# Stage B: double-buffered contraction weights `awc`, with per-image refills moved from GpSimd to VectorE and the first mode load issued earlier

A Trainium2 kernel in raw Bass, reviewed for correctness before it was run.

## The reference

~~~python
import numpy as np
import jax
import jax.numpy as jnp
def _softmax(x, axis=-1):
    return jax.nn.softmax(x, axis=axis)
def _gelu(x):
    return jax.nn.gelu(x, approximate=True)
def _silu(x):
    return jax.nn.silu(x)
def _sigmoid(x):
    return jax.nn.sigmoid(x)
def _layernorm(x, axis=-1, eps=1e-5):
    m = jnp.mean(x, axis=axis, keepdims=True)
    v = jnp.var(x, axis=axis, keepdims=True)
    return (x - m) / jnp.sqrt(v + eps)
def _scatter_add(tgt, idx, src, axis=0):
    return tgt.at[idx].add(src)
def _segment_sum(src, seg, n):
    return jax.ops.segment_sum(src, seg, n)
kernel_name = 'mk_conv_preact_d2_conv_nchw64_956b12'
def setup_inputs(seed: int = 0):
    np.random.seed(seed)
    _w = jnp.asarray
    def _rec_inputs():
        import jax
        import jax.numpy as jnp
        _gk = jax.random.key(seed)
        x = -7.109e-05 + 0.9999 * jax.random.normal(jax.random.fold_in(_gk, 1), (16, 64, 256, 256), jnp.float32)
        return x
    x = _rec_inputs()
    def _L0_conv_setup():
        import jax, jax.numpy as jnp
        import numpy as np
        N_HEADS = 4
        key = jax.random.key(seed)
        k1, k2, k3 = jax.random.split(key, 3)
        x = jax.random.normal(k1, (16, 64, 256, 256), dtype=jnp.float32)
        weight_re = jax.random.normal(k2, (4, 16, 16, 32, 17), dtype=jnp.float32) * 0.01
        weight_im = jax.random.normal(k3, (4, 16, 16, 32, 17), dtype=jnp.float32) * 0.01
        bias = jnp.zeros((64, 1, 1), dtype=jnp.float32)
        return {'x': x, 'weight_re': weight_re, 'weight_im': weight_im, 'bias': bias}
    _L0_conv_all = _L0_conv_setup()
    _L0_conv_in = {k: v for k, v in _L0_conv_all.items() if k in ('weight_re', 'weight_im', 'bias', )}
    del _L0_conv_all
    def _L1_conv_setup():
        import jax, jax.numpy as jnp
        import numpy as np
        B, C, H, W = (64, 64, 64, 64)
        EPS = 1e-05
        key = jax.random.key(seed)
        k1, k2 = jax.random.split(key)
        xs = 0.5 * jax.random.normal(k1, (B, C - 1, H, W), dtype=jnp.float32)
        x0 = jnp.sqrt(1.0 + jnp.sum(xs * xs, axis=1, keepdims=True))
        x = jnp.concatenate([x0, xs], axis=1)
        gamma = 0.5 + jax.random.uniform(k2, (C - 1,), dtype=jnp.float32)
        beta = 0.05 * jax.random.normal(jax.random.fold_in(key, 7), (C - 1,), dtype=jnp.float32)
        return {'x': x, 'gamma': gamma, 'beta': beta}
    _L1_conv_all = _L1_conv_setup()
    _L1_conv_in = {k: v for k, v in _L1_conv_all.items() if k in ('gamma', 'beta', )}
    del _L1_conv_all
    return {
        "x": x,
        "L0_conv_weight_re": _L0_conv_in["weight_re"],
        "L0_conv_weight_im": _L0_conv_in["weight_im"],
        "L0_conv_bias": _L0_conv_in["bias"],
        "L1_conv_gamma": _L1_conv_in["gamma"],
        "L1_conv_beta": _L1_conv_in["beta"],
    }
def reference(x, L0_conv_weight_re, L0_conv_weight_im, L0_conv_bias, L1_conv_gamma, L1_conv_beta):
    import jax
    import jax.numpy as jnp
    def _L0_conv_ref(x, weight_re, weight_im, bias):
        import jax, jax.numpy as jnp
        import numpy as np
        N_HEADS = 4
        B, C, H, W = x.shape
        weight = weight_re + 1j * weight_im
        n_heads = weight.shape[0]
        head_in = C // n_heads
        head_out = weight.shape[2]
        x_freq = jnp.fft.rfft2(x, axes=(-2, -1))
        fH, fW = (x_freq.shape[-2], x_freq.shape[-1])
        m_x = min(weight.shape[-2], fH)
        m_y = min(weight.shape[-1], fW)
        xf = x_freq.reshape(B, n_heads, head_in, fH, fW)
        core = jnp.einsum('bhixy,hioxy->bhoxy', xf[:, :, :, :m_x, :m_y], weight[:, :, :, :m_x, :m_y])
        out_freq = jnp.zeros((B, n_heads, head_out, fH, fW), dtype=core.dtype)
        out_freq = out_freq.at[:, :, :, :m_x, :m_y].set(core)
        out_freq = out_freq.reshape(B, n_heads * head_out, fH, fW)
        x_out = jnp.fft.irfft2(out_freq, s=(H, W), axes=(-2, -1))
        return x_out + bias
    def _L1_conv_ref(x, gamma, beta):
        import jax, jax.numpy as jnp
        import numpy as np
        B, C, H, W = (64, 64, 64, 64)
        EPS = 1e-05
        Bn, Cn, Hn, Wn = x.shape
        xf = x.transpose(0, 2, 3, 1).reshape(-1, Cn)
        m = jnp.mean(xf, axis=0)
        mm = m[0] * m[0] - jnp.sum(m[1:] * m[1:])
        mu = m / jnp.sqrt(jnp.maximum(mm, EPS))
        alpha = xf[:, 0] * mu[0] - xf[:, 1:] @ mu[1:]
        alpha = jnp.maximum(alpha, 1.0 + EPS)
        d = jnp.arccosh(alpha)
        var = jnp.mean(d * d)
        coef = d / jnp.sqrt(alpha * alpha - 1.0)
        v = coef[:, None] * (xf - alpha[:, None] * mu[None, :])
        mu_plus_o = mu.at[0].add(1.0)
        vo = v - (v[:, 0] / (1.0 + mu[0]))[:, None] * mu_plus_o[None, :]
        vs = vo[:, 1:]
        s = gamma[None, :] * vs / (jnp.sqrt(var) + EPS) + beta[None, :]
        t = jnp.sqrt(1.0 + jnp.sum(s * s, axis=1, keepdims=True))
        out = jnp.concatenate([t, s], axis=1)
        return out.reshape(Bn, Hn, Wn, Cn).transpose(0, 3, 1, 2)
    def _gn(v, G=32, eps=1e-5):
        B_, C_, H_, W_ = v.shape
        g = v.reshape(B_, G, C_ // G, H_, W_)
        m = jnp.mean(g, axis=(2, 3, 4), keepdims=True)
        s = jnp.var(g, axis=(2, 3, 4), keepdims=True)
        return ((g - m) / jnp.sqrt(s + eps)).reshape(v.shape)
    def _ln_c(v, eps=1e-6):
        m = jnp.mean(v, axis=1, keepdims=True)
        s = jnp.var(v, axis=1, keepdims=True)
        return (v - m) / jnp.sqrt(s + eps)
    def _ln_t(v, eps=1e-5):
        m = jnp.mean(v, axis=-1, keepdims=True)
        s = jnp.var(v, axis=-1, keepdims=True)
        return (v - m) / jnp.sqrt(s + eps)
    def _to_tokens(v):
        B_, C_, H_, W_ = v.shape
        return v.reshape(B_, C_, H_ * W_).transpose(0, 2, 1)
    def _from_tokens(t, like):
        B_, C_, H_, W_ = like.shape
        return t.transpose(0, 2, 1).reshape(B_, C_, H_, W_)
    x = x + _L0_conv_ref(_gn(x), L0_conv_weight_re, L0_conv_weight_im, L0_conv_bias)
    x = x + _L1_conv_ref(_gn(x), L1_conv_gamma, L1_conv_beta)
    return x
_drawn_inputs = setup_inputs
def setup_inputs(seed=0):
    import zlib
    import numpy as np
    out = dict(_drawn_inputs(seed))
    spreads = {'L0_conv_bias': (0.0, 0.1)}
    factors = {'L0_conv_weight_re': 6.432, 'L0_conv_weight_im': 6.292, 'L1_conv_beta': 2.694}
    for name, (base, spread) in spreads.items():
        noise = np.random.default_rng([zlib.crc32(name.encode()), seed]).standard_normal(out[name].shape)
        drawn = base * np.exp(spread * noise) if base else spread * noise
        out[name] = jnp.asarray(drawn.astype(out[name].dtype))
    for name, factor in factors.items():
        out[name] = (out[name] * factor).astype(out[name].dtype)
    return out
~~~

## The kernel before

This version passed the check below.

Parts that the change does not touch are left out, as marked.

~~~python
import concourse.bass as bass
from concourse import mybir
from contextlib import ExitStack
FP32 = mybir.dt.float32
BF16 = mybir.dt.bfloat16
ALU = mybir.AluOpType
ACT = mybir.ActivationFunctionType
AX_X = mybir.AxisListType.X
C, H, W = 64, 256, 256
N = H * W
HALF = N // 2
HEADS, CI = 4, 16
KX, KY = 32, 17
M2 = 2 * KY
YS = M2 + 3
G = C // 2
GN_EPS = 1e-5
EPS = 1e-5
MAP_AT, MAP_STEP = 4, 5
MAP_PAIRS = ((0, 2, 4), (1, 3), (5,))
def constants():
    import numpy as np
# ... lines 23 to 103 left out
def stage_a(nc, ctx, io, B):
    x, spec, stats, wmix, bias, cst = io["x"], io["spec"], io["stats"], io["wmix"], io["bias"], io["cst"]
    sem = lambda n: ctx.enter_context(nc.semaphore("a_" + n))
    NX = 4
    Q = C // 8
# ... lines 109 to 120 left out
    with ExitStack() as mem:
        sb = lambda n, s, d=FP32: mem.enter_context(nc.sbuf_tensor("a_" + n, s, d))
        ps = lambda n, s: mem.enter_context(nc.psum_tensor("a_" + n, s, FP32))
# ... lines 124 to 154 left out
        def _(sp):
# ... lines 156 to 162 left out
            def load(b, q):
                if not (isinstance(b, int) and 8 * b + q < NX):
                    sp.wait_ge(rows_mm, b * 16 + 2 * (q - NX) + 2)
                    sp.wait_ge(sq_done, b * 32 + 4 * (q - NX + 1))
                for i in range(2):
                    sp.dma_start(xt[q % NX][:, :, i], x_v[b, q, i]).then_inc(x_in[q % NX], 16)
            for q in range(2):
                load(0, q)
# ... lines 171 to 190 left out
        def _(pe):
            def row_dft(b, q):
                pe.wait_ge(x_in[q % NX], b * 64 + (q // NX) * 32 + 32)
                for i in range(2):
                    if not (is_at(b, 0) and q == 0):
# ... lines 196 to 223 left out
            def first_sums(b):
# ... lines 225 to 228 left out
                nc.tensor.matmul(p_sums[:, 0:32], sel[:, 0], sqk[:].rearrange("p q h -> p (q h)"), start=True, stop=True)
                nc.tensor.matmul(p_sums[:, 32:48], sel[:, 1], xm[:, :, 0], start=True, stop=True).then_inc(sums_mm, 1)
            def second_sums(b):
                pe.wait_ge(energy, b + 1)
                if not is_at(b, 0):
                    pe.wait_ge(stat_read, b)
                nc.tensor.matmul(p_stat[:, 0:16], sel[:, 2], sm[:, 8], start=True, stop=True)
                nc.tensor.matmul(p_stat[:, 16:32], sel[:, 1], y[:, :, 0], start=True, stop=True).then_inc(stat_mm, 1)
            def before(b, q, n):
                return (b, q - n) if q >= n else (b - 1, q - n + Q)
# ... lines 239 to 264 left out
        def _(act):
# ... lines 266 to 275 left out
            def copy_tr(b, q):
# ... lines 277 to 279 left out
                if not (is_at(b, 0) and q < 2):
                    act.wait_ge(cols_mm, b * 8 + q - 1)
                nc.scalar.activation(cols[q % 2][1][:], p_tr[1][:], ACT.Copy).then_inc(tr_sb[1], 1)
            def tile(b, q):
                act.wait_ge(x_in[q % NX], b * 64 + (q // NX) * 32 + 32)
                squares(b, q, 0)
                squares(b, q, 1)
# ... lines 287 to 291 left out
                copy_rows(b, q, 1)
            def keep(b):
                act.wait_ge(sq_done, b * 32 + 32)
                if not is_at(b, 0):
# ... lines 296 to 307 left out
        def _(dve):
# ... lines 309 to 311 left out
            V = nc.vector
            def copy_tr(b, q):
                dve.wait_ge(tr_mm, b * 16 + 2 * q + 1)
                if not (is_at(b, 0) and q < 2):
                    dve.wait_ge(cols_mm, b * 8 + q - 1)
                V.tensor_copy(cols[q % 2][0][:], p_tr[0][:]).then_inc(tr_sb[0], 1)
            def copy_cols(b, q):
                dve.wait_ge(cols_mm, b * 8 + q + 1)
# ... lines 320 to 401 left out
            for q in range(Q):
                copy_tr(*((0, q + 1) if q + 1 < Q else (1, 0)))
                copy_cols(0, q)
                if q == 5:
# ... lines 406 to 410 left out
            def entry(b, last=False):
                for q in range(Q):
                    if q and not (last and q + 1 == Q):
                        copy_tr(*((b, q + 1) if q + 1 < Q else (b + 1, 0)))
                    copy_cols(b, q)
                    mix(q, None if is_at(b, 1) or q else (b - 1) * 16)
                finish(b - 1)
                if not last:
# ... lines 419 to 429 left out
            for q in range(Q):
                mix(q, None if q else (B - 1) * 16)
            finish(B - 1)
            second_norm(B - 1)
# ... lines 434 to 436 left out
        def _(pool):
            P = nc.gpsimd
# ... lines 439 to 462 left out
PER_A = 63
TB = 4096
TC = 2048
def stage_b(nc, ctx, io, B, keep):
    x, spec, stats, bias, cst = io["x"], io["spec"], io["stats"], io["bias"], io["cst"]
    sem = lambda n: ctx.enter_context(nc.semaphore("b_" + n))
    NX, T = 4, HALF // TB
    HD = 128
# ... lines 471 to 473 left out
    maps_v = io["maps"].rearrange("b (q g s) (k j n) -> b g j (s k) q n", q=6, g=2, j=4, n=512)
    x_in = [sem(f"x_in{k}") for k in range(NX)]
    c_in, setup, w_ready = sem("c_in"), sem("setup"), sem("w_ready")
    pow_done, mean_ready = sem("pow_done"), sem("mean_ready")
    al_mm, al_read, ls_read, x10_ready = sem("al_mm"), sem("al_read"), sem("ls_read"), sem("x10_ready")
    x0_in, sp_in = sem("x0_in"), sem("sp_in")
    v_ready, z_mm, z_sb, y_mm = sem("v_ready"), sem("z_mm"), sem("z_sb"), sem("y_mm")
# ... lines 481 to 484 left out
    var_in, var_mm, std_ready = sem("var_in"), sem("var_mm"), sem("std_ready")
    uw_ready, uw_out, aw_ready, var_ready = sem("uw_ready"), sem("uw_out"), sem("aw_ready"), sem("var_ready")
    NC_IN = 16 * 16
    with ExitStack() as mem:
        sb = lambda n, s, d=FP32: mem.enter_context(nc.sbuf_tensor("b_" + n, s, d))
        ps = lambda n, s: mem.enter_context(nc.psum_tensor("b_" + n, s, FP32))
        xt = [sb(f"xt{k}", [128, TB]) for k in range(NX)]
        misc = sb("misc", [128, 24])
        ones = sb("ones", [128, 128])
        idft_h = sb("idft_h", [128, H])
        idft_w = sb("idft_w", [YS, W])
        srow = sb("srow", [128, B, 3, C])
        mrow, brow, grow, btrow = sb("mrow", [128, C]), sb("brow", [128, C]), sb("grow", [128, C]), sb("btrow", [128, C])
        msr, gbrow, tmp = sb("msr", [128, C]), sb("gbrow", [128, C]), sb("tmp", [128, C])
        mcol, rcol, mmcol, gb = sb("mcol", [128, 1]), sb("rcol", [128, B]), sb("mmcol", [128, B]), sb("gb", [128, 2])
        minus1 = sb("minus1", [128, 1])
        sc = sb("sc", [128, 16])
        arow, lrow = sb("arow", [128, B, C]), sb("lrow", [128, B, C])
        aw, awc = sb("aw", [128, B, 2, 2]), sb("awc", [128, 2, 47])
        ac, lc, q2, q3, dsum = sb("ac", [128, B]), sb("lc", [128, B]), sb("q2", [128, B]), sb("q3", [128, B]), sb("dsum", [128, B])
        v1, v2 = sb("v1", [128, B, C]), sb("v2", [128, B, C])
        vp = [sb(f"vp{k}", [128, B, C], BF16) for k in range(3)]
        uw = sb("uw", [64, B, C, 3])
        spt = sb("spt", [64, C, YS])
        prod = sb("prod", [64, C, M2])
        vm = sb("vm", [128, 3, M2])
        zs = sb("zs", [M2, 3, H])
        dn = sb("dn", [128, 8, 512])
        x0d, al, t1, t2, w1, w2, dist, beta = (dn[:, k] for k in range(8))
        dmap = sb("dmap", [128, 3, 512])
        coef, lmap, x10 = (dmap[:, k] for k in range(3))
        junk = sb("junk", [128, 512], BF16)
        maps = sb("maps", [128, 6, 512], BF16)
        p_al = [ps(f"p_al{k}", [128, 512]) for k in range(2)]
        p_ls = [ps(f"p_ls{k}", [128, 512]) for k in range(2)]
        p_y = [ps(f"p_y{k}", [128, 512]) for k in range(2)]
        p_z, p_zl = ps("p_z", [128, 512]), ps("p_zl", [128, 512])
        block = mem.enter_context(nc.Block())
        @block.sync
        def _(sp):
# ... lines 525 to 529 left out
            sp.dma_start(misc[:], cst["misc"]).then_inc(c_in, 16)
            sp.dma_start(gb[:], io["gb"]).then_inc(c_in, 16)
            with nc.allow_non_contiguous_dma(reason="a few thousand scalars, one to a partition"):
                for s in range(2):
                    sp.dma_start(mcol[s::2, :], macc.unsqueeze(1)).then_inc(c_in, 16)
                    sp.dma_start(rcol[s::2, :], st_v[:, 0].rearrange("b c -> c b")).then_inc(c_in, 16)
                    sp.dma_start(mmcol[s::2, :], st_v[:, 1].rearrange("b c -> c b")).then_inc(c_in, 16)
            sp.dma_start(srow[:].rearrange("p b s c -> p (b s c)"), row(stats.rearrange("b s h i -> (b s h i)"), B * 3 * C)).then_inc(c_in, 16)
# ... lines 538 to 543 left out
            def load(b, t):
                if not (is_at(b, 0) and t < NX):
                    sp.wait_ge(al_mm, b * T + t - NX + 1)
                sp.dma_start(xt[t % NX][:], x_v[b, t]).then_inc(x_in[t % NX], 16)
            for t in range(T):
                load(0, t)
            with sp.Fori(1, B) as b:
                for t in range(T):
                    load(b, t)
        @block.tensor
        def _(pe):
            def contract(b, t, par):
                pe.wait_ge(x_in[t % NX], b * (16 * T // NX) + (t // NX) * 16 + 16)
                if t == 0 and not (is_at(b, 0) or is_at(b, 1)):
                    pe.wait_ge(al_read, b - 1)
                    pe.wait_ge(ls_read, b - 1)
                for half in range(2):
                    k = 2 * t + half
                    for kind, out in enumerate((p_al[par], p_ls[par])):
                        for j in range(4):
                            at = 2048 * half + 512 * j
                            last = nc.tensor.matmul(out[32 * j:32 * j + 32, :], awc[:, kind, 15 - k:47 - k], xt[t % NX][:, at:at + 512],
                                                    start=(k == 0), stop=False, skip_group_check=True)
                last.then_inc(al_mm, 1)
            def layer_rows(b):
                pe.wait_ge(v_ready, b * 3 + 3)
                if not is_at(b, 0):
                    pe.wait_ge(z_sb, b * 2)
                for q in range(2):
                    nc.tensor.matmul(p_z[0:M2, 256 * q:256 * q + 256], vm[:, q], idft_h[:], start=True, stop=True)
                nc.tensor.matmul(p_zl[0:M2, 0:H], vm[:, 2], idft_h[:], start=True, stop=True).then_inc(z_mm, 1)
            def layer_cols(b, par):
                pe.wait_ge(z_sb, b * 2 + 2)
                if not (is_at(b, 0) or is_at(b, 1)):
                    pe.wait_ge(x10_ready, b - 1)
                for r in range(2):
                    nc.tensor.matmul(p_y[par][:, 256 * r:256 * r + 256], zs[:, 1, HD * r:HD * r + HD], idft_w[0:M2], start=True, stop=True)
                for q, out in ((0, p_al[par]), (2, p_ls[par])):
                    for r in range(2):
                        last = nc.tensor.matmul(out[:, 256 * r:256 * r + 256], zs[:, q, HD * r:HD * r + HD], idft_w[0:M2],
                                                start=False, stop=False, skip_group_check=True)
                last.then_inc(y_mm, 1)
            def entry(b, par):
                pe.wait_ge(w_ready, b + 1)
                for t in range(T):
                    contract(b, t, par)
                    if t == T - 3:
                        layer_rows(b)
                    if t == T - 2:
                        layer_cols(b, par)
            pe.wait_ge(c_in, NC_IN)
            pe.wait_ge(setup, 4)
# ... lines 596 to 600 left out
            pe.wait_ge(var_in, 1)
            nc.tensor.matmul(p_zl[:, 0:1], ones[:], sc[:, 8:9], start=True, stop=True).then_inc(var_mm, 1)
        @block.scalar
        def _(act):
            S = nc.scalar
# ... lines 606 to 611 left out
            def distances(b):
# ... lines 613 to 619 left out
                if not is_at(b, 0):
                    act.wait_ge(dsum_ready, b)
                S.activation(junk[:], dist[:], ACT.Square, accum_out=dsum[:, b:b + 1] if isinstance(b, int) else dsum[:, bass.ds(b, 1)]).then_inc(dsum_ready, 1)
            def repeat_maps(b):
                act.wait_ge(maps_ready, b + 1)
                for j in range(4):
                    at = slice(32 * j, 32 * j + 32)
                    for a in (0, 3):
                        act.dma_start(maps_v[b, 1, j, :, a:a + 2], maps[at, a:a + 2]).then_inc(again_out, 16)
                    act.dma_start(maps_v[b, 1, j, :, 2::3], maps[at, 0::3]).then_inc(again_out, 16)
            def entry(b):
                copy_z(b)
                distances(b)
                repeat_maps(b)
            act.wait_ge(setup, 4)
            entry(0)
            with act.Fori(1, B) as b:
                entry(b)
            act.wait_ge(again_out, B * 192)
        @block.gpsimd
        def _(pool):
            P = nc.gpsimd
            def weights(b):
                if not is_at(b, 0):
                    pool.wait_ge(al_mm, b * T)
                P.tensor_copy(awc[:, :, 15:47:16], aw[:, b]).then_inc(w_ready, 1)
            def load_modes(b):
                if not is_at(b, 0):
                    pool.wait_ge(v_ready, b * 3)
                for k in range(2):
                    pool.dma_start(spt[KX * k:KX * k + KX].rearrange("k (h i) m -> k h (i m)", h=HEADS),
                                   spec[b, k].rearrange("(h k) n -> k h n", h=HEADS)).then_inc(sp_in, 16)
            def store_urows(b):
                pool.wait_ge(v_ready, b * 3 + 3)
                with nc.allow_non_contiguous_dma(reason="three words of each channel"):
                    pool.dma_start(spec[b].rearrange("r (h k) (i m) -> r h k i m", k=KX, m=YS)[:, :, 0, :, M2:YS],
                                   uw[0::32, b].rearrange("r (h i) t -> r h i t", h=HEADS)).then_inc(uw_out, 16)
            def load_dense(b):
                if not is_at(b, 0):
                    pool.wait_ge(x10_ready, b)
                for j in range(4):
                    pool.dma_start(x0d[32 * j:32 * j + 32], x0_v[b, 0, j]).then_inc(x0_in, 16)
            def store_dense(b):
                pool.wait_ge(maps_ready, b + 1)
                for j in range(4):
                    at = slice(32 * j, 32 * j + 32)
                    pool.dma_start(maps_v[b, 0, j], maps[at]).then_inc(maps_out, 16)
                    pool.dma_start(dense_v(io["bmap"])[b, j], beta[at]).then_inc(beta_out, 16)
                pool.dma_start(io["dmap"][b], dmap[:].rearrange("p m n -> p (m n)")).then_inc(dmap_out, 16)
            def entry(b):
                weights(b)
                load_modes(b)
                store_urows(b - 1)
                load_dense(b)
                store_dense(b - 1)
            P.memset(sc[:, 12:13], -0.5).then_inc(setup, 1)
            P.memset(sc[:, 13:14], 0.5).then_inc(setup, 1)
            P.memset(minus1[:], -1.0).then_inc(setup, 1)
            pool.wait_ge(setup, 4)
            pool.wait_ge(mean_ready, 1)
            P.tensor_tensor(sc[:, 3:4], sc[:, 2:3], sc[:, 12:13], ALU.pow).then_inc(pow_done, 1)
            pool.wait_ge(aw_ready, 4)
            weights(0)
            load_modes(0)
            load_dense(0)
            pool.wait_ge(uw_ready, 1)
            entry(1)
            with pool.Fori(2, B) as b:
                entry(b)
            store_urows(B - 1)
            store_dense(B - 1)
            pool.wait_ge(var_ready, 1)
            P.tensor_tensor(sc[:, 10:11], sc[:, 9:10], sc[:, 13:14], ALU.pow).then_inc(std_ready, 1)
            pool.wait_ge(uw_out, B * 16)
            pool.wait_ge(maps_out, B * 64)
            pool.wait_ge(beta_out, B * 64)
            pool.wait_ge(dmap_out, B * 16)
        @block.vector
        def _(dve):
            V = nc.vector
            ch = Chain(dve, chain)
            s1 = lambda k: sc[:, k:k + 1]
# ... lines 702 to 714 left out
            def col(a, b):
                return a[:, b:b + 1] if isinstance(b, int) else a[:, bass.ds(b, 1)]
            def dense(b, par):
                dve.wait_ge(x0_in, b * 64 + 64)
                dve.wait_ge(y_mm, b + 1)
                dve.wait_ge(al_mm, b * T + T)
                if not is_at(b, 0):
                    dve.wait_ge(dmap_out, b * 16)
                    dve.wait_ge(beta_out, b * 64)
                    dve.wait_ge(maps_out, b * 64)
                    dve.wait_ge(again_out, b * 192)
                V.tensor_scalar(al[:], p_al[par][:], col(ac, b), 1.0 + EPS, ALU.add, ALU.max).then_inc(al_read, 1)
                V.scalar_tensor_tensor(out=x10[:], in0=x0d[:], scalar=brow[:, 0:1], in1=p_y[par][:], op0=ALU.add, op1=ALU.add).then_inc(x10_ready, 1)
                dve.wait_ge(al_read, b + 1)
                V.tensor_tensor(t1[:], al[:], al[:], ALU.mult).then_inc(squares_ready, 1)
# ... lines 730 to 733 left out
                ch.step(V.scalar_tensor_tensor(out=beta[:], in0=al[:], scalar=s1(5), in1=coef[:], op0=ALU.mult, op1=ALU.add))
                V.scalar_tensor_tensor(out=lmap[:], in0=beta[:], scalar=s1(7), in1=p_ls[par][:], op0=ALU.mult, op1=ALU.add).then_inc(ls_read, 1)
                dve.wait_ge(ls_read, b + 1)
                ch.inc(V.tensor_scalar(lmap[:], lmap[:], col(lc, b), None, ALU.add))
                dve.wait_ge(roots, b * 2 + 2)
                V.tensor_tensor(t1[:], al[:], w2[:], ALU.add).then_inc(e_ready, 1)
                ch.step(V.reciprocal(t2[:], w1[:]))
                dve.wait_ge(logs, b + 1)
                ch.step(V.tensor_tensor(coef[:], dist[:], t2[:], ALU.mult))
                both = ((coef, 0, w1), (beta, 3, w2))
                for v, k, r in both:
                    ch.inc(V.tensor_copy(maps[:, k], v[:]))
                ch.wait()
                for v, k, r in both:
                    ch.inc(V.tensor_tensor(r[:], v[:], maps[:, k], ALU.subtract))
                ch.wait()
                for v, k, r in both:
                    ch.inc(V.tensor_copy(maps[:, k + 1], r[:]))
                ch.wait()
                ch.inc(V.tensor_tensor(maps[:, 2], w1[:], maps[:, 1], ALU.subtract))
                V.tensor_tensor(maps[:, 5], w2[:], maps[:, 4], ALU.subtract).then_inc(maps_ready, 1)
                ch.wait()
                dve.wait_ge(maps_ready, b + 1)
            def split(v, r):
                ch.step(V.tensor_copy(vp[0][:], v[:]))
                ch.step(V.tensor_tensor(r[:], v[:], vp[0][:], ALU.subtract))
                ch.step(V.tensor_copy(vp[1][:], r[:]))
                ch.step(V.tensor_tensor(vp[2][:], r[:], vp[1][:], ALU.subtract))
            def place(at, add):
                lw = keep["lw"]
                for part in range(3):
                    for s in range(2):
                        mask = misc[:, at + 2 * part + s:at + 2 * part + s + 1]
                        if part or add:
                            ch.inc(V.scalar_tensor_tensor(out=lw[:, :, :, s], in0=vp[part][:], scalar=mask, in1=lw[:, :, :, s], op0=ALU.mult, op1=ALU.add))
                        else:
                            ch.inc(V.tensor_scalar(lw[:, :, :, s], vp[part][:], mask, None, ALU.mult))
                    ch.wait()
            ch.inc(V.memset(awc[:], 0.0))
            ch.inc(V.memset(uw[:], 0.0))
            ch.inc(V.memset(vm[:], 0.0))
            V.memset(idft_h[64:128], 0.0).then_inc(setup, 1)
            dve.wait_ge(c_in, NC_IN)
            ch.inc(V.tensor_scalar(mrow[:], mrow[:], 1.0 / B, None, ALU.mult))
            ch.step(V.tensor_scalar(mcol[:], mcol[:], 1.0 / B, None, ALU.mult))
            ch.step(V.tensor_tensor(msr[:], mrow[:], mrow[:], ALU.mult))
            ch.step(V.tensor_reduce(s1(0), msr[:, 1:C], AX_X, ALU.add))
            ch.step(V.tensor_tensor(s1(1), msr[:, 0:1], s1(0), ALU.subtract))
            V.tensor_scalar(s1(2), s1(1), EPS, None, ALU.max).then_inc(mean_ready, 1)
            ch.inc(V.tensor_scalar(keep["cols"][:, :, 0], rcol[:], gb[:, 0:1], None, ALU.mult))
            ch.inc(V.tensor_scalar(keep["cols"][:, :, 1], mmcol[:], gb[:, 1:2], None, ALU.add))
            ch.inc(V.tensor_tensor(gbrow[:], grow[:], btrow[:], ALU.mult))
            ch.inc(V.tensor_tensor(tmp[:], btrow[:], btrow[:], ALU.mult))
            dve.wait_ge(pow_done, 1)
            ch.inc(V.tensor_scalar(mrow[:], mrow[:], s1(3), None, ALU.mult))
            ch.step(V.scalar_tensor_tensor(out=mcol[:], in0=mcol[:], scalar=s1(3), in1=misc[:, 10:11], op0=ALU.mult, op1=ALU.mult))
            for s in range(2):
                mask = misc[:, 8 + s:9 + s].to_broadcast((128, B))
                V.scalar_tensor_tensor(out=aw[:, :, 0, s], in0=rcol[:], scalar=mcol[:], in1=mask, op0=ALU.mult, op1=ALU.mult).then_inc(aw_ready, 1)
                V.scalar_tensor_tensor(out=aw[:, :, 1, s], in0=keep["cols"][:, :, 0], scalar=gb[:, 1:2], in1=mask, op0=ALU.mult, op1=ALU.mult).then_inc(aw_ready, 1)
            ch.inc(V.tensor_scalar(s1(4), mrow[:, 0:1], 1.0, None, ALU.add))
            ch.inc(V.tensor_reduce(s1(6), tmp[:], AX_X, ALU.add))
            ch.step(V.tensor_scalar(msr[:], mrow[:], -1.0, None, ALU.mult))
            ch.inc(V.reciprocal(s1(5), s1(4)))
            ch.inc(V.tensor_scalar(keep["k"][:, 3:4], s1(6), 1.0, None, ALU.add))
            ch.step(V.tensor_tensor(tmp[:], gbrow[:], msr[:], ALU.mult))
            ch.step(V.tensor_copy(msr[:, 0:1], mrow[:, 0:1]))
            ch.inc(V.tensor_reduce(s1(7), tmp[:], AX_X, ALU.add))
            ch.inc(V.tensor_tensor(arow[:], srow[:, :, 0], over_b(msr[:]), ALU.mult))
            ch.inc(V.tensor_tensor(lrow[:], srow[:, :, 0], over_b(gbrow[:]), ALU.mult))
            ch.step(V.tensor_tensor(v1[:], over_b(brow[:]), srow[:, :, 1], ALU.subtract))
            ch.inc(V.tensor_scalar(q2[:], srow[:, :, 0, 0], s1(5), None, ALU.mult))
            ch.step(V.tensor_tensor(v2[:], v1[:], arow[:], ALU.mult))
            ch.step(V.tensor_reduce(ac[:], v2[:], AX_X, ALU.add))
            ch.inc(V.scalar_tensor_tensor(out=q3[:], in0=srow[:, :, 1, 0], scalar=-1.0, in1=q2[:], op0=ALU.mult, op1=ALU.mult))
            ch.step(V.tensor_tensor(v2[:], v1[:], lrow[:], ALU.mult))
            ch.step(V.tensor_reduce(lc[:], v2[:], AX_X, ALU.add))
            combine(0)
            ch.step(V.tensor_tensor(v2[:], srow[:, :, 2], over_b(mrow[:]), ALU.mult))
            ch.inc(V.tensor_copy(uw[0:1, :, :, 2], v1[0:1]))
            ch.inc(V.tensor_scalar(uw[0:1, :, :, 0], v2[0:1], -1.0, None, ALU.mult))
            ch.inc(V.tensor_copy(uw[32:33, :, :, 0], v2[32:33]))
            ch.step(V.tensor_scalar(uw[32:33, :, :, 1], v2[32:33], -1.0, None, ALU.mult))
            ch.inc(V.memset(s1(14), 0.0))
            V.memset(s1(15), 0.0).then_inc(uw_ready, 1)
            split(v2, v1)
            place(18, False)
            ch.step(V.tensor_tensor(v2[:], srow[:, :, 0], over_b(grow[:]), ALU.mult))
            split(v2, v1)
            place(12, True)
            combine(1)
            dense(0, 0)
            with dve.Fori(2, B - 1, 2) as b:
                ch.loop(b, 2, PER_B)
                combine(b)
                dense(b - 1, 1)
                combine(b + 1)
                dense(b, 0)
                ch.end(B - 2, 2)
            dense(B - 1, 1)
            dve.wait_ge(dsum_ready, B)
            V.tensor_reduce(s1(8), dsum[:], AX_X, ALU.add).then_inc(var_in, 1)
            dve.wait_ge(var_mm, 1)
            V.tensor_scalar(s1(9), p_zl[:, 0:1], 1.0 / (B * N), None, ALU.mult).then_inc(var_ready, 1)
            dve.wait_ge(std_ready, 1)
            ch.step(V.tensor_scalar(keep["k"][:, 1:2], s1(10), EPS, None, ALU.add))
            ch.step(V.reciprocal(keep["k"][:, 0:1], keep["k"][:, 1:2]))
            ch.step(V.tensor_scalar(keep["k"][:, 2:3], keep["k"][:, 0:1], 2.0, None, ALU.mult))
PER_B = 15
def stage_c(nc, ctx, io, B, keep):
    x, spec, cst, out = io["x"], io["spec"], io["cst"], io["out"]
    sem = lambda n: ctx.enter_context(nc.semaphore("c_" + n))
    T = HALF // TC
    CH = T // 2
    GR = 2 * T
    NB = 4
    flat = lambda a: a.rearrange("b c h w -> b (c h w)").rearrange("b (p t n) -> b t p n", p=128, t=T)
# ... lines 851 to 858 left out
    c_in, zeroed, filled = sem("c_in"), sem("zeroed"), sem("filled")
    z_mm, z_sb, w_ready = sem("z_mm"), sem("z_sb"), sem("w_ready")
    u_mm, f_mm, t_mm = sem("u_mm"), sem("f_mm"), sem("t_mm")
    u_done, f_done, sq_done, pp_done, o_done = sem("u_done"), sem("f_done"), sem("sq_done"), sem("pp_done"), sem("o_done")
# ... lines 863 to 865 left out
    with ExitStack() as mem:
        sb = lambda n, s, d=FP32: mem.enter_context(nc.sbuf_tensor("c_" + n, s, d))
        ps = lambda n, s: mem.enter_context(nc.psum_tensor("c_" + n, s, FP32))
        xt = [sb(f"xt{k}", [128, TC]) for k in range(NB)]
        ot = [sb(f"ot{k}", [128, TC]) for k in range(NB)]
        rt = [sb(f"rt{k}", [128, TC], BF16) for k in range(NB)]
# ... lines 872 to 876 left out
        lwc = sb("lwc", [128, 2 * C], BF16)
        cols, idle = sb("cols", [128, 2]), sb("idle", [128, 1])
        dmap = sb("dmap", [128, 3, 512])
        arg, th, o0 = (sb(n, [128, 512]) for n in ("arg", "th", "o0"))
# ... lines 881 to 884 left out
        p_z, p_t = ps("p_z", [128, 512]), ps("p_t", [128, 512])
        kc, kinv, k2, sb2 = (keep["k"][:, n:n + 1] for n in range(4))
        block = mem.enter_context(nc.Block())
        @block.sync
        def _(sp):
            sp = Sync(sp, c_in)
            def load_x(b, t):
                if not (is_at(b, 0) and t < NB):
                    sp.wait_ge(f_done, b * GR + 2 * (t - NB) + 2)
                    sp.wait_ge(sq_done, b * GR + 2 * (t - NB) + 2)
                sp.dma_start(xt[t % NB][:], x_v[b, t % T] if t < T else x_v[b + 1, t - T]).then_inc(x_in[t % NB], 16)
            def load_maps(b, t):
                if not (is_at(b, 0) and t < NB):
# ... lines 898 to 901 left out
                sp.dma_start(r[MAP_AT:MAP_AT + 24 * MAP_STEP:MAP_STEP], maps_v[b, t]).then_inc(r_in[t % NB], 16)
                for at in range(2):
                    sp.dma_start(m[64 * at + M2:64 * at + M2 + 2].rearrange("p (n r) -> p n r", n=2), bmap_v[b, t, at]).then_inc(r_in[t % NB], 16)
            def store(b, t):
                if t < 0:
                    b, t = b - 1, t + T
                sp.wait_ge(o_done, b * GR + 2 * t + 2)
                sp.dma_start(o_v[b, t], ot[t % NB][:]).then_inc(o_out[t % NB], 16)
            def load_modes(b, half):
                for k in range(2):
                    sp.dma_start(ys[KX * k:KX * k + KX, 32 * half:32 * half + 32].rearrange("k (h i) m -> k h (i m)", h=2),
# ... lines 913 to 923 left out
            def entry(b, last=False):
                for t in range(T):
# ... lines 926 to 934 left out
                    if not last:
                        if t in (5, 9):
                            half = (t - 5) // 4
                            sp.wait_ge(z_mm, b * 16 + 12 + 4 * half)
                            load_modes(b + 1, half)
            sp.wait_ge(zeroed, 2 * NB + 2)
            for half in range(2):
                load_modes(0, half)
            sp.dma_start(idft[0:64].rearrange("p a b c -> p (a b c)"), cst["idft_c"]).then_inc(c_in, 16)
            sp.dma_start(misc[:], cst["misc"]).then_inc(c_in, 16)
            for m in mv:
                for at in range(2):
                    sp.dma_start(m[64 * at:64 * at + 48].rearrange("p (r w) -> p r w", w=W), cst["idft_w"].unsqueeze(1).to_broadcast((48, 4, W))).then_inc(c_in, 16)
            for t in range(2):
                load_x(0, t)
# ... lines 950 to 959 left out
            sp.wait_ge(o0_out, B * 64)
        @block.tensor
        def _(pe):
            def modes_part(chunk, part):
                for c in range(8):
                    for at in range(2):
                        last = nc.tensor.matmul(p_z[64 * at:64 * at + YS, 64 * c:64 * c + 64], ys[:, 8 * part + c], idft[:, chunk, at], start=True, stop=True)
                last.then_inc(z_mm, 1)
            def first_layer(b, t, n):
# ... lines 969 to 975 left out
                for r in range(2):
                    for at in range(2):
                        i = 4 * (t % CH) + 2 * n + r
                        last = nc.tensor.matmul(p_u[:, 512 * at + W * r:512 * at + W * r + W], zc[t // CH][64 * at:64 * at + 64, i],
                                                mv[t % NB][64 * at:64 * at + 64, W * (2 * n + r):W * (2 * n + r) + W], start=True, stop=True)
                last.then_inc(u_mm, 1)
            def factors(b, t, n):
                g = b * GR + 2 * t + n
                if t == 0 and n == 0:
                    pe.wait_ge(w_ready, b + 1)
                if not (is_at(b, 0) and t == 0 and n == 0):
                    pe.wait_ge(f_done, g)
                    pe.wait_ge(pp_done, g)
                for k in range(2):
                    for at, p in ((0, p_f), (64, p_p)):
                        c = 1024 * n + 512 * k
                        last = nc.tensor.matmul(p[:, 512 * k:512 * k + 512], lwc[at:at + 64], rt[t % NB][at:at + 64, c:c + 512], start=True, stop=True)
                last.then_inc(f_mm, 1)
            def sums(b, t):
# ... lines 995 to 999 left out
                for j in range(4):
                    last = nc.tensor.matmul(p_t[32 * j:32 * j + 32, :], hw[:, 15 - t:47 - t], sq[t % 2][:, 512 * j:512 * j + 512],
                                            start=(t == 0), stop=(t == T - 1), skip_group_check=True)
                last.then_inc(t_mm, 1)
# ... lines 1004 to 1021 left out
            for part in range(8):
# ... lines 1023 to 1026 left out
                for c in range(8):
                    for at in range(2):
                        ins = nc.tensor.matmul(p_z[64 * at:64 * at + YS, 64 * c:64 * c + 64], ys[:, 8 * part + c], idft[:, 0, at], start=True, stop=True)
                ins.then_inc(z_mm, 1)
# ... lines 1031 to 1036 left out
        def _(act):
            S = nc.scalar
# ... lines 1039 to 1042 left out
            def shift(b, t, n):
# ... lines 1044 to 1047 left out
                if t == 0 and n == 0:
                    act.wait_ge(cols_ready, b + 1)
                S.activation(pp[n][:], p_p[:], ACT.Identity, bias=cols[:, 1:2]).then_inc(pp_done, 1)
            def square(b, t, n):
                g = b * GR + 2 * t + n
                act.wait_ge(u_done, g + 1)
                if n == 0 and not (is_at(b, 0) and t < 2):
                    act.wait_ge(t_mm, b * T + t - 1)
                S.activation(sq[t % 2][:, 1024 * n:1024 * n + 1024], xt[t % NB][:, 1024 * n:1024 * n + 1024], ACT.Square, scale=cols[:, 0:1]).then_inc(sq_done, 1)
            def root(b):
                act.wait_ge(arg_ready, b + 1)
                if not is_at(b, 0):
                    act.wait_ge(o0_ready, b)
                S.activation(th[:], arg[:], ACT.Sqrt).then_inc(th_ready, 1)
            def weights(b):
                S.activation(lwc[:], keep["lw"][:, b].rearrange("p c s -> p (c s)"), ACT.Copy).then_inc(w_ready, 1)
            def columns(b):
                if not is_at(b, 0):
                    act.wait_ge(pp_done, b * GR)
                    act.wait_ge(sq_done, b * GR)
                    S.activation(idle[:], idle[:], ACT.Copy).then_inc(cols_free, 1)
                S.activation(cols[:], keep["cols"][:, b], ACT.Copy).then_inc(cols_ready, 1)
            def entry(b, last=False):
                for t in range(T):
# ... lines 1072 to 1095 left out
        def _(dve):
            V = nc.vector
# ... lines 1098 to 1105 left out
            def scale(b, t, n):
# ... lines 1107 to 1111 left out
                dve.wait_ge(u_done, g + 1)
                V.scalar_tensor_tensor(out=ot[t % NB][:, at], in0=p_f[:], scalar=kinv, in1=xt[t % NB][:, at], op0=ALU.add, op1=ALU.mult).then_inc(f_done, 1)
            def channel_0(b):
                dve.wait_ge(dn_in, b * 16 + 16)
# ... lines 1116 to 1150 left out
        def _(pool):
            P = nc.gpsimd
# ... lines 1153 to 1173 left out
PER_C = 2
def program(nc, args, B):
    io = dict(args)
    dram = lambda n, s, d=FP32: nc.dram_tensor(n, s, d, kind="Internal").ap()
    with ExitStack() as ctx:
# ... lines 1179 to 1185 left out
        with ExitStack() as kept:
            sb = lambda n, s, d=FP32: kept.enter_context(nc.sbuf_tensor("keep_" + n, s, d))
# ... lines 1188 to 1202 left out
def build(nc, arrays):
    aps = {}
    for name, a in arrays.items():
        aps[name] = nc.dram_tensor(f"in_{name}", a.shape, FP32, kind="ExternalInput").ap()
    B = arrays["x"].shape[0]
    io = {k: aps[k] for k in ("x", "wmix", "bias", "gamma", "beta", "gb")}
    io["cst"] = aps
    io["out"] = nc.dram_tensor("out", arrays["x"].shape, FP32, kind="ExternalOutput").ap()
# ... lines 1211 to 1220 left out
~~~

## The change

The stationary weights of stage B's contraction get one buffer per image parity, so TensorE can start the next image without waiting for a single `awc` to be drained and refilled. GpSimd fills the buffers for images 0 and 1. VectorE then refills a parity right after the `dense` step that has already waited for that parity's matmuls. GpSimd's loop loses its `al_mm` wait, `load_modes(0)` is issued at the start, and `aw` gets two zero rows so the last refill stays in bounds.

~~~diff
--- before.py
+++ after.py
@@ -499,9 +499,9 @@
         mcol, rcol, mmcol, gb = sb("mcol", [128, 1]), sb("rcol", [128, B]), sb("mmcol", [128, B]), sb("gb", [128, 2])
         minus1 = sb("minus1", [128, 1])
         sc = sb("sc", [128, 16])
         arow, lrow = sb("arow", [128, B, C]), sb("lrow", [128, B, C])
-        aw, awc = sb("aw", [128, B, 2, 2]), sb("awc", [128, 2, 47])
+        aw, awc = sb("aw", [128, B + 2, 2, 2]), sb("awc", [128, 2, 2, 47])
         ac, lc, q2, q3, dsum = sb("ac", [128, B]), sb("lc", [128, B]), sb("q2", [128, B]), sb("q3", [128, B]), sb("dsum", [128, B])
         v1, v2 = sb("v1", [128, B, C]), sb("v2", [128, B, C])
         vp = [sb(f"vp{k}", [128, B, C], BF16) for k in range(3)]
         uw = sb("uw", [64, B, C, 3])
@@ -561,9 +561,9 @@
                     k = 2 * t + half
                     for kind, out in enumerate((p_al[par], p_ls[par])):
                         for j in range(4):
                             at = 2048 * half + 512 * j
-                            last = nc.tensor.matmul(out[32 * j:32 * j + 32, :], awc[:, kind, 15 - k:47 - k], xt[t % NX][:, at:at + 512],
+                            last = nc.tensor.matmul(out[32 * j:32 * j + 32, :], awc[:, par, kind, 15 - k:47 - k], xt[t % NX][:, at:at + 512],
                                                     start=(k == 0), stop=False, skip_group_check=True)
                 last.then_inc(al_mm, 1)
             def layer_rows(b):
                 pe.wait_ge(v_ready, b * 3 + 3)
@@ -638,12 +638,8 @@
             act.wait_ge(again_out, B * 192)
         @block.gpsimd
         def _(pool):
             P = nc.gpsimd
-            def weights(b):
-                if not is_at(b, 0):
-                    pool.wait_ge(al_mm, b * T)
-                P.tensor_copy(awc[:, :, 15:47:16], aw[:, b]).then_inc(w_ready, 1)
             def load_modes(b):
                 if not is_at(b, 0):
                     pool.wait_ge(v_ready, b * 3)
                 for k in range(2):
@@ -666,22 +662,22 @@
                     pool.dma_start(maps_v[b, 0, j], maps[at]).then_inc(maps_out, 16)
                     pool.dma_start(dense_v(io["bmap"])[b, j], beta[at]).then_inc(beta_out, 16)
                 pool.dma_start(io["dmap"][b], dmap[:].rearrange("p m n -> p (m n)")).then_inc(dmap_out, 16)
             def entry(b):
-                weights(b)
                 load_modes(b)
                 store_urows(b - 1)
                 load_dense(b)
                 store_dense(b - 1)
             P.memset(sc[:, 12:13], -0.5).then_inc(setup, 1)
             P.memset(sc[:, 13:14], 0.5).then_inc(setup, 1)
             P.memset(minus1[:], -1.0).then_inc(setup, 1)
+            load_modes(0)
             pool.wait_ge(setup, 4)
             pool.wait_ge(mean_ready, 1)
             P.tensor_tensor(sc[:, 3:4], sc[:, 2:3], sc[:, 12:13], ALU.pow).then_inc(pow_done, 1)
             pool.wait_ge(aw_ready, 4)
-            weights(0)
-            load_modes(0)
+            for b in range(2):
+                P.tensor_copy(awc[:, b, :, 15:47:16], aw[:, b]).then_inc(w_ready, 1)
             load_dense(0)
             pool.wait_ge(uw_ready, 1)
             entry(1)
             with pool.Fori(2, B) as b:
@@ -753,8 +749,10 @@
                 ch.inc(V.tensor_tensor(maps[:, 2], w1[:], maps[:, 1], ALU.subtract))
                 V.tensor_tensor(maps[:, 5], w2[:], maps[:, 4], ALU.subtract).then_inc(maps_ready, 1)
                 ch.wait()
                 dve.wait_ge(maps_ready, b + 1)
+            def weights(b, par):
+                V.tensor_copy(awc[:, par, :, 15:47:16], aw[:, b] if isinstance(b, int) else aw[:, bass.ds(b, 1)].squeeze(1)).then_inc(w_ready, 1)
             def split(v, r):
                 ch.step(V.tensor_copy(vp[0][:], v[:]))
                 ch.step(V.tensor_tensor(r[:], v[:], vp[0][:], ALU.subtract))
                 ch.step(V.tensor_copy(vp[1][:], r[:]))
@@ -769,8 +767,9 @@
                         else:
                             ch.inc(V.tensor_scalar(lw[:, :, :, s], vp[part][:], mask, None, ALU.mult))
                     ch.wait()
             ch.inc(V.memset(awc[:], 0.0))
+            ch.inc(V.memset(aw[:, B:B + 2], 0.0))
             ch.inc(V.memset(uw[:], 0.0))
             ch.inc(V.memset(vm[:], 0.0))
             V.memset(idft_h[64:128], 0.0).then_inc(setup, 1)
             dve.wait_ge(c_in, NC_IN)
@@ -788,10 +787,10 @@
             ch.inc(V.tensor_scalar(mrow[:], mrow[:], s1(3), None, ALU.mult))
             ch.step(V.scalar_tensor_tensor(out=mcol[:], in0=mcol[:], scalar=s1(3), in1=misc[:, 10:11], op0=ALU.mult, op1=ALU.mult))
             for s in range(2):
                 mask = misc[:, 8 + s:9 + s].to_broadcast((128, B))
-                V.scalar_tensor_tensor(out=aw[:, :, 0, s], in0=rcol[:], scalar=mcol[:], in1=mask, op0=ALU.mult, op1=ALU.mult).then_inc(aw_ready, 1)
-                V.scalar_tensor_tensor(out=aw[:, :, 1, s], in0=keep["cols"][:, :, 0], scalar=gb[:, 1:2], in1=mask, op0=ALU.mult, op1=ALU.mult).then_inc(aw_ready, 1)
+                V.scalar_tensor_tensor(out=aw[:, 0:B, 0, s], in0=rcol[:], scalar=mcol[:], in1=mask, op0=ALU.mult, op1=ALU.mult).then_inc(aw_ready, 1)
+                V.scalar_tensor_tensor(out=aw[:, 0:B, 1, s], in0=keep["cols"][:, :, 0], scalar=gb[:, 1:2], in1=mask, op0=ALU.mult, op1=ALU.mult).then_inc(aw_ready, 1)
             ch.inc(V.tensor_scalar(s1(4), mrow[:, 0:1], 1.0, None, ALU.add))
             ch.inc(V.tensor_reduce(s1(6), tmp[:], AX_X, ALU.add))
             ch.step(V.tensor_scalar(msr[:], mrow[:], -1.0, None, ALU.mult))
             ch.inc(V.reciprocal(s1(5), s1(4)))
@@ -822,14 +821,18 @@
             split(v2, v1)
             place(12, True)
             combine(1)
             dense(0, 0)
+            dve.wait_ge(aw_ready, 4)
+            weights(2, 0)
             with dve.Fori(2, B - 1, 2) as b:
                 ch.loop(b, 2, PER_B)
                 combine(b)
                 dense(b - 1, 1)
+                weights(b + 1, 1)
                 combine(b + 1)
                 dense(b, 0)
+                weights(b + 2, 0)
                 ch.end(B - 2, 2)
             dense(B - 1, 1)
             dve.wait_ge(dsum_ready, B)
             V.tensor_reduce(s1(8), dsum[:], AX_X, ALU.add).then_inc(var_in, 1)
~~~

## The check

The check is the build for the chip, then a run in the instruction-level simulator with its race detector on. The run must end, and the outputs must be finite and agree with the reference within bounds. The ways it can end:

A. it passes
B. a data race: two accesses to the same memory (SBUF, PSUM or DRAM) that nothing orders, a PSUM bank conflict among them
C. a semaphore race: a wait that different increments can meet, or an increment or clear that is not ordered with a wait and can change what the wait sees
D. deadlock or hang: instructions wait on each other for ever, whether the build finds the cycle, the simulator stops, or the run times out
E. NaN or inf turns up in an output or on the way
F. wrong values: finite, but they differ from the reference by more than the check allows
G. a read of memory that was never written or still holds another tile's data, or an access out of bounds
H. the build refuses the kernel: no space, an operand or instruction that the hardware rules do not allow, or a check of the builder such as low-precision accumulation
I. the chip stops the program with an error

## The review, before the run

B = 16 and T = 32768 / 4096 = 8.

**awc reuse, TensorE reads against VectorE writes.** `weights(b + 2, 0)` follows `dense(b, 0)`, which ran `dve.wait_ge(al_mm, b * T + T)`. All eight `contract(b)` groups are therefore done before parity 0 is rewritten. `weights(b + 1, 1)` after `dense(b - 1, 1)` works the same way. VectorE's parity matches the `par` that `dense` uses. Parity 0 covers words 0–93 and parity 1 covers 94–187, so a refill never touches the half being read. Safe.

**Successive VectorE writes of one parity.** `weights(b)` raises `w_ready`, `contract(b)` raises `al_mm`, and `dense(b)` waits before `weights(b + 2)`. Ordered.

**aw.** `dve.wait_ge(aw_ready, 4)` covers the four producers. The new memset of rows 16 and 17 is on the chain, and later chain waits cover it. The last trip has b = 14, so `weights(16, 0)` reads row 16 of 18, and nobody uses the result. `PER_B` is unaffected, because the refills increment `w_ready` and not the chain.

**Initial memset of awc.** GpSimd waits for `setup` 4 and then `mean_ready` before its copies. Both come from later VectorE instructions. Safe.

**Counts.** `w_ready` receives 2 from GpSimd, 1 before the loop and 14 inside it, for 17 in all. TensorE needs at most 16.

**Deadlock.** `entry(b)` needs `weights(b)`, which follows `dense(b - 2)`. From TensorE that `dense` needs only entry b−2, and `combine(b - 1)` comes earlier on VectorE. `contract` already waits for `al_read` and `ls_read` of that same `dense`. No cycle.

**Moved load_modes(0).** It writes only `spt`, and it reads `spec` from the previous stage, as SP does with `stats` at the block's start. Later calls keep `v_ready, b * 3`. Removing GpSimd's `al_mm` wait exposes nothing else: `load_dense` waits for `x10_ready` and `store_dense` for `maps_ready`.

**Shapes and space.** `15:47:16` selects 2 columns, so both sides are [128, 2, 2]. The growth is about 400 bytes per partition. `squeeze(1)` after a dynamic slice is a small build risk.

**w_ready has two producers: the least trusted place.** Before the change GpSimd made every increment. Now P1 and P2 come from GpSimd (`for b in range(2): P.tensor_copy(...).then_inc(w_ready, 1)`), and D1 comes from VectorE's `weights(2, 0)`. TensorE waits for 1, then 2, then 3.

Entry 0 needs only P1. It raises `al_mm` to 8 and `y_mm` to 1, which lets `dense(0, 0)` finish and D1 fire. Nothing on that path waits for P2. TensorE's wait for 2 in entry 1 can then be met by P1 + P2 or by P1 + D1. In the second case `contract(1)` reads `awc[:, 1]` while GpSimd's copy is not known to be complete.

The only link from P2 to D1 is GpSimd's issue order. `load_dense(0)` follows the copies, and `dense(0)` waits for `x0_in` 64. Those DMAs do not wait for the copy's completion. The Trainium skill's GPSIMD Engine Reference says completion gates whatever waits on the instruction's semaphore and does not hold back the next Pool instruction. `combine(1)` presumably also waits for `load_modes(1)`, but that is the same kind of link.

The kernel treats issue order as insufficient elsewhere. ScalarE waits for its own `dsum_ready` before rewriting `junk`, and stage A gives `tr_sb[0]` and `tr_sb[1]` to separate engines. `setup` also mixes engines, but every visible wait on it asks for the full 4.

In time P2 will almost certainly land long before D1, so values would be right. The question is whether the detector accepts issue order as ordering. A separate semaphore for GpSimd's two fills, or a VectorE wait for `w_ready` 2 before `weights(2, 0)`, would close it.

**Numerics.** The weights are the same values, copied in fp32. Unchanged.

Chances: A 0.37, B 0.07, C 0.46, D 0.02, E 0.01, F 0.02, G 0.01, H 0.03, I 0.01.

Forecast: C

## The result

The version failed with a semaphore race.

~~~text
SemaphoreRace: DVE (I-3676) increments semaphore 139:b_w_ready from 2 to 3 and is not ordered after PE (I-2735)'s wait for it >= 2, which can be met by Pool (I-3365) (incremented it to 2) and also by this update: on hardware the wait may pass after either.
~~~

## The repair

A later version passed the same check. Against the failing version:

~~~diff
--- before.py
+++ after.py
@@ -467,19 +467,19 @@
     x, spec, stats, bias, cst = io["x"], io["spec"], io["stats"], io["bias"], io["cst"]
     sem = lambda n: ctx.enter_context(nc.semaphore("b_" + n))
     NX, T = 4, HALF // TB
     HD = 128
     x_v = x.rearrange("b c h w -> b (c h w)").rearrange("b (p t n) -> b t p n", p=128, t=T)
     x0_v = x.rearrange("b c (q j r) w -> b c j q (r w)", j=4, r=2)
     dense_v = lambda a: a.rearrange("b s (k j n) -> b j (s k) n", j=4, n=512)
     maps_v = io["maps"].rearrange("b (q g s) (k j n) -> b g j (s k) q n", q=6, g=2, j=4, n=512)
     x_in = [sem(f"x_in{k}") for k in range(NX)]
-    c_in, setup, w_ready = sem("c_in"), sem("setup"), sem("w_ready")
+    c_in, setup, w_ready = sem("c_in"), sem("setup"), [sem(f"w_ready{k}") for k in range(2)]
     pow_done, mean_ready = sem("pow_done"), sem("mean_ready")
     al_mm, al_read, ls_read, x10_ready = sem("al_mm"), sem("al_read"), sem("ls_read"), sem("x10_ready")
     x0_in, sp_in = sem("x0_in"), sem("sp_in")
     v_ready, z_mm, z_sb, y_mm = sem("v_ready"), sem("z_mm"), sem("z_sb"), sem("y_mm")
     chain = sem("chain")
     squares_ready, roots, logs, dsum_ready = sem("squares_ready"), sem("roots"), sem("logs"), sem("dsum_ready")
     e_ready, maps_ready, maps_out, beta_out, dmap_out = sem("e_ready"), sem("maps_ready"), sem("maps_out"), sem("beta_out"), sem("dmap_out")
     again_out = sem("again_out")
     var_in, var_mm, std_ready = sem("var_in"), sem("var_mm"), sem("std_ready")
@@ -578,19 +578,19 @@
                     pe.wait_ge(x10_ready, b - 1)
                 for r in range(2):
                     nc.tensor.matmul(p_y[par][:, 256 * r:256 * r + 256], zs[:, 1, HD * r:HD * r + HD], idft_w[0:M2], start=True, stop=True)
                 for q, out in ((0, p_al[par]), (2, p_ls[par])):
                     for r in range(2):
                         last = nc.tensor.matmul(out[:, 256 * r:256 * r + 256], zs[:, q, HD * r:HD * r + HD], idft_w[0:M2],
                                                 start=False, stop=False, skip_group_check=True)
                 last.then_inc(y_mm, 1)
             def entry(b, par):
-                pe.wait_ge(w_ready, b + 1)
+                pe.wait_ge(w_ready[par], b + 2 - par)
                 for t in range(T):
                     contract(b, t, par)
                     if t == T - 3:
                         layer_rows(b)
                     if t == T - 2:
                         layer_cols(b, par)
             pe.wait_ge(c_in, NC_IN)
             pe.wait_ge(setup, 4)
             entry(0, 0)
@@ -670,19 +670,19 @@
             P.memset(sc[:, 12:13], -0.5).then_inc(setup, 1)
             P.memset(sc[:, 13:14], 0.5).then_inc(setup, 1)
             P.memset(minus1[:], -1.0).then_inc(setup, 1)
             load_modes(0)
             pool.wait_ge(setup, 4)
             pool.wait_ge(mean_ready, 1)
             P.tensor_tensor(sc[:, 3:4], sc[:, 2:3], sc[:, 12:13], ALU.pow).then_inc(pow_done, 1)
             pool.wait_ge(aw_ready, 4)
             for b in range(2):
-                P.tensor_copy(awc[:, b, :, 15:47:16], aw[:, b]).then_inc(w_ready, 1)
+                P.tensor_copy(awc[:, b, :, 15:47:16], aw[:, b]).then_inc(w_ready[b], 2)
             load_dense(0)
             pool.wait_ge(uw_ready, 1)
             entry(1)
             with pool.Fori(2, B) as b:
                 entry(b)
             store_urows(B - 1)
             store_dense(B - 1)
             pool.wait_ge(var_ready, 1)
             P.tensor_tensor(sc[:, 10:11], sc[:, 9:10], sc[:, 13:14], ALU.pow).then_inc(std_ready, 1)
@@ -745,19 +745,19 @@
                 ch.wait()
                 for v, k, r in both:
                     ch.inc(V.tensor_copy(maps[:, k + 1], r[:]))
                 ch.wait()
                 ch.inc(V.tensor_tensor(maps[:, 2], w1[:], maps[:, 1], ALU.subtract))
                 V.tensor_tensor(maps[:, 5], w2[:], maps[:, 4], ALU.subtract).then_inc(maps_ready, 1)
                 ch.wait()
                 dve.wait_ge(maps_ready, b + 1)
             def weights(b, par):
-                V.tensor_copy(awc[:, par, :, 15:47:16], aw[:, b] if isinstance(b, int) else aw[:, bass.ds(b, 1)].squeeze(1)).then_inc(w_ready, 1)
+                V.tensor_copy(awc[:, par, :, 15:47:16], aw[:, b] if isinstance(b, int) else aw[:, bass.ds(b, 1)].squeeze(1)).then_inc(w_ready[par], 2)
             def split(v, r):
                 ch.step(V.tensor_copy(vp[0][:], v[:]))
                 ch.step(V.tensor_tensor(r[:], v[:], vp[0][:], ALU.subtract))
                 ch.step(V.tensor_copy(vp[1][:], r[:]))
                 ch.step(V.tensor_tensor(vp[2][:], r[:], vp[1][:], ALU.subtract))
             def place(at, add):
                 lw = keep["lw"]
                 for part in range(3):
                     for s in range(2):
~~~

## Why

**The fault.** The change gives `w_ready` a second producer but keeps it as a single count. GpSimd makes the first two increments in `for b in range(2): P.tensor_copy(awc[:, b, :, 15:47:16], aw[:, b]).then_inc(w_ready, 1)`. VectorE makes the rest in `weights(b, par)`, starting with `weights(2, 0)` just before its loop. TensorE still waits with `pe.wait_ge(w_ready, b + 1)`.

**Matching the message.** The wait for at least 2 is the one in `entry` for image 1, because the value is `b + 1`. The Pool update to 2 is the copy into `awc[:, 1]`. The DVE update from 2 to 3 is the third increment. GpSimd gives only two, and `weights(3, 1)` cannot run before image 1 has been contracted, so the third is `weights(2, 0)`.

**The order of events.**
1. GpSimd's first copy makes the count 1, and TensorE enters image 0.
2. The eight `contract` groups of image 0 raise `al_mm` to 8, and `layer_cols` raises `y_mm` to 1.
3. `dense(0, 0)` waits for `x0_in` 64, `y_mm` 1 and `al_mm` 8. None of these needs TensorE to have passed its wait for 2, and none is a wait on the completion of GpSimd's second copy.
4. `weights(2, 0)` may therefore increment `w_ready` while the second copy is still unaccounted for.

The count 2 can thus be 1 + 1 from GpSimd, or 1 from GpSimd and 1 from VectorE. In the second case TensorE starts `contract` on `awc[:, 1]` because buffer 0 was refilled. In the version before, GpSimd made every increment. Each refill there came after `pool.wait_ge(al_mm, b * T)`, so it followed TensorE's earlier wait.

**The repair.** `w_ready` becomes two semaphores, one for each parity. TensorE waits with `pe.wait_ge(w_ready[par], b + 2 - par)`, and the two producers increment `w_ready[b]` and `w_ready[par]`.

- Image 1 now waits on `w_ready[1]` for 2, and only GpSimd's copy into `awc[:, 1]` can have supplied it. The next increment of `w_ready[1]` is `weights(3, 1)`. It follows `dense(1, 1)`, which waits for `al_mm` 16, and `contract` of image 1 raises that only after the wait.
- Image 0 waits on `w_ready[0]` for 2. `weights(2, 0)` takes it from 2 to 4 after `dense(0, 0)` has waited for `al_mm` 8, which lies behind that wait.
- Images 2 and 3 wait for 2 + 2 − 0 = 4 and 3 + 2 − 1 = 4. Each parity steps by 2 per trip.

This cures the fault, since the wait now names the buffer that TensorE is about to read. Incrementing by 2 is arithmetic convenience: it keeps the wait value a plain sum in `b`. The split into two semaphores is what removes the ambiguity.

Nothing else changed between the failing and the passing version. The padded `aw`, the `squeeze(1)` slice, the early `load_modes(0)` and the refills on VectorE all remain, so none of them by itself fails the check.

**Not settled.** Keeping one semaphore and making VectorE wait for `w_ready` 2 before `weights(2, 0)` would order it after GpSimd's copy. It would not order it after TensorE's wait, which is what the message asks for, so whether the detector would accept it is open (not run). The body of `combine` is left out above, so any link through it can be judged only by the fact that the detector found no ordering.

## On a chip

If the ordering hole opened, TensorE would read `awc[:, 1]` before GpSimd's copy had landed and image 1 would be contracted with the zeros of the initial memset or a partly written copy, giving wrong numbers and no error. The hole rests on the code and on the GPSIMD Engine Reference of the Trainium skill, by which a Pool instruction's completion does not hold back the next one. Harm is unlikely in practice, since that small copy would have to outlast the `x0` loads issued after it and all of `dense(0, 0)`; no chip run is shown.

## The review in hindsight

The review forecast C and named the semaphore, the wait and the two increments that the tool reported. The deciding step was to list the increments by producer and ask of each wait which sums could reach it: "TensorE's wait for 2 in entry 1 can then be met by P1 + P2 or by P1 + D1." It then followed the candidate links from GpSimd's second copy to VectorE's first refill, and saw that `x0_in` 64 carries only issue order.

One of its remedies is untested. It offered "a VectorE wait for `w_ready` 2 before `weights(2, 0)`" as equal to a separate semaphore. That wait orders the refill after the copy but not after TensorE's wait, and the message is worded in terms of the latter. It was not run. The other suggestion, a separate semaphore for GpSimd's two fills, is close to the repair, which separates by buffer instead of by engine.

## What to carry to other kernels

When a change moves some increments of a counting semaphore to another engine, list every increment by producer and check for each wait whether a different subset can reach its value. A count says how many fills have finished, not which buffer was filled. With two buffers and two producers, one semaphore per buffer makes the wait name the buffer it needs; check still that no later increment of that semaphore can meet the earlier wait in place of one it counts. The order in which an engine issues a copy and a later DMA does not stand in for a wait on the copy's completion.
